# Start-up of the first projection: finer loads, hi/lo split and matmul order of the first contraction tile, with fewer warm-up matmuls

A Trainium2 kernel in raw Bass, reviewed for correctness before it was run.

## The reference

~~~python
import numpy as np
import jax
import jax.numpy as jnp
def _softmax(x, axis=-1):
    return jax.nn.softmax(x, axis=axis)
def _gelu(x):
    return jax.nn.gelu(x, approximate=True)
def _silu(x):
    return jax.nn.silu(x)
def _sigmoid(x):
    return jax.nn.sigmoid(x)
def _layernorm(x, axis=-1, eps=1e-05):
    m = jnp.mean(x, axis=axis, keepdims=True)
    v = jnp.var(x, axis=axis, keepdims=True)
    return (x - m) / jnp.sqrt(v + eps)
def _scatter_add(tgt, idx, src, axis=0):
    return tgt.at[idx].add(src)
def _segment_sum(src, seg, n):
    return jax.ops.segment_sum(src, seg, n)
kernel_name = 'mk_xattn_seq_d1_seqx_r2_aae670'
def setup_inputs(seed: int=0):
    np.random.seed(seed)
    _w = jnp.asarray
    def _rec_inputs():
        import jax
        import jax.numpy as jnp
        _rk = jax.random.key(seed)
        x = -0.000125 + 0.9999 * jax.random.normal(jax.random.fold_in(_rk, 1), (8, 100, 1024), jnp.float32)
        _lenS = 100 - jax.random.randint(jax.random.fold_in(_rk, 7), (8,), 0, max(1, 100 // 4) + 1, jnp.int32)
        _lenS2 = 722 - jax.random.randint(jax.random.fold_in(_rk, 8), (8,), 0, max(1, 722 // 4) + 1, jnp.int32)
        _ctx_1024P = jax.random.normal(jax.random.fold_in(_rk, 11), (8, 16, 512), jnp.float32)
        _ctx_1024c = jax.random.dirichlet(jax.random.fold_in(_rk, 511), 0.3 * jnp.ones((16,), jnp.float32), (8, 722))
        _ctx_1024t = jnp.einsum('bsk,bkd->bsd', _ctx_1024c, _ctx_1024P)
        _ctx_1024t = _ctx_1024t * jax.lax.rsqrt(jnp.mean(jnp.square(_ctx_1024t)) + 1e-12) * 0.953939
        ctx_1024 = 4.13588e-05 + 0.999923 * (_ctx_1024t + 0.3 * jax.random.normal(jax.random.fold_in(_rk, 611), (8, 722, 512), jnp.float32))
        return (x, ctx_1024)
    x, ctx_1024 = _rec_inputs()
    def _L0_xattn_setup():
        import jax, jax.numpy as jnp
        import numpy as np
        EPS = 1e-06
        def _rmsnorm(x, w):
            var = jnp.mean(jnp.square(x), axis=-1, keepdims=True)
            return x * jax.lax.rsqrt(var + EPS) * w
        key = jax.random.key(seed)
        ks = jax.random.split(key, 6)
        B, N, M = (4, 2048, 1024)
        d_model, memory_dim = (1024, 512)
        hidden_states = jax.random.normal(ks[0], (B, N, d_model), dtype=jnp.float32)
        memory = jax.random.normal(ks[1], (B, M, memory_dim), dtype=jnp.float32)
        W_mem = jax.random.normal(ks[2], (d_model, memory_dim), dtype=jnp.float32) / np.sqrt(memory_dim)
        W_gate = jax.random.normal(ks[3], (d_model, 2 * d_model), dtype=jnp.float32) / np.sqrt(2 * d_model)
        b_gate = jax.random.normal(ks[4], (d_model,), dtype=jnp.float32) * 0.01
        norm_w = jnp.ones((d_model,), dtype=jnp.float32)
        return {'hidden_states': hidden_states, 'memory': memory, 'W_mem': W_mem, 'W_gate': W_gate, 'b_gate': b_gate, 'norm_w': norm_w}
    _L0_xattn_all = _L0_xattn_setup()
    _L0_xattn_in = {k: v for k, v in _L0_xattn_all.items() if k in ('W_mem', 'W_gate', 'b_gate', 'norm_w')}
    del _L0_xattn_all
    return {'x': x, 'ctx_1024': ctx_1024, 'L0_xattn_W_mem': _L0_xattn_in['W_mem'], 'L0_xattn_W_gate': _L0_xattn_in['W_gate'], 'L0_xattn_b_gate': _L0_xattn_in['b_gate'], 'L0_xattn_norm_w': _L0_xattn_in['norm_w']}
def reference(x, ctx_1024, L0_xattn_W_mem, L0_xattn_W_gate, L0_xattn_b_gate, L0_xattn_norm_w):
    import jax
    import jax.numpy as jnp
    def _L0_xattn_ref(hidden_states, memory, W_mem, W_gate, b_gate, norm_w):
        import jax, jax.numpy as jnp
        import numpy as np
        EPS = 1e-06
        def _rmsnorm(x, w):
            var = jnp.mean(jnp.square(x), axis=-1, keepdims=True)
            return x * jax.lax.rsqrt(var + EPS) * w
        D = hidden_states.shape[-1]
        memory_proj = jnp.einsum('bme,de->bmd', memory, W_mem)
        scores = jnp.einsum('bnd,bmd->bnm', hidden_states, memory_proj) / jnp.sqrt(jnp.float32(D))
        attn = jax.nn.softmax(scores, axis=-1)
        memory_context = jnp.einsum('bnm,bmd->bnd', attn, memory_proj)
        gate_input = jnp.concatenate([hidden_states, memory_context], axis=-1)
        gate = jax.nn.sigmoid(jnp.einsum('bnf,df->bnd', gate_input, W_gate) + b_gate)
        fused = hidden_states + gate * memory_context
        return _rmsnorm(fused, norm_w)
    x = _L0_xattn_ref(x, ctx_1024, L0_xattn_W_mem, L0_xattn_W_gate, L0_xattn_b_gate, L0_xattn_norm_w)
    return x
_drawn_inputs = setup_inputs
def setup_inputs(seed=0):
    import zlib
    import numpy as np
    out = dict(_drawn_inputs(seed))
    spreads = {'L0_xattn_norm_w': (1.0, 0.2)}
    factors = {'L0_xattn_b_gate': 50.344}
    for name, (base, spread) in spreads.items():
        noise = np.random.default_rng([zlib.crc32(name.encode()), seed]).standard_normal(out[name].shape)
        drawn = base * np.exp(spread * noise) if base else spread * noise
        out[name] = jnp.asarray(drawn.astype(out[name].dtype))
    for name, factor in factors.items():
        out[name] = (out[name] * factor).astype(out[name].dtype)
    return out
~~~

## The kernel before

This version passed the check below.

Parts that the change does not touch are left out, as marked.

~~~python
from contextlib import ExitStack
import concourse.bass as bass
from concourse import mybir
B, N, D = 8, 100, 1024
M, C = 722, 512
P = 128
R = B * N
H = R // 2
KD, KC = D // P, C // P
MT = M // P
ML = M - MT * P
SPILL, REST = 42, ML - 42
MH = M // 2
BANK = 512
WB = KD * P
EPS = 1e-6
WARM_UP = 31
FIRST, ROWS = 416, R - P
SLICES = ((FIRST, FIRST + P), (FIRST + P, ROWS))
GROUPS = ((0, 3), (3, 6), (6, 8))
TURNED = 512
FC = TURNED // 4
Q = 32
J_MEM = 0
J_GX = J_MEM + KD // 2
J_MC = J_GX + KD
J_G2 = J_MC + KD // 2
STEPS = [(0, 0, FIRST), (1, 0, FIRST), (0, FIRST, ROWS)] + [(t, 0, FIRST) for t in range(2, KD)] \
    + [(t, FIRST, ROWS) for t in range(1, KD)]
NT = len(STEPS)
LAST = NT + len(GROUPS) - 1
END0 = STEPS.index((KD - 1, 0, FIRST))
SPLIT_AT = {n: n + 2 for n in range(KD - 2)}
def build(nc, xT, x_last, ctxT, ctxN, w_mem, w_gate_x, w_mem_t, w_gate_mc, b_gate, norm_w, norm_row, outT, out_rows):
    F32, F32R = mybir.dt.float32, mybir.dt.float32r
    ALU, ACT, AX = mybir.AluOpType, mybir.ActivationFunctionType, mybir.AxisListType
    top = ExitStack()
    with top:
        def sb(scope, name, shape, dt=F32):
            return scope.enter_context(nc.sbuf_tensor(name, shape, dt))
        def sem(name):
            return top.enter_context(nc.semaphore(name))
        act_hi = sb(top, "act_hi", [P, KD, R], F32R)
        act_lo = sb(top, "act_lo", [P, KD, R], F32R)
        q_hi = sb(top, "q_hi", [P, KC, R], F32R)
        q_lo = sb(top, "q_lo", [P, KC, R], F32R)
        acc = sb(top, "acc", [P, KD, R])
        w_stage = sb(top, "w_stage", [P, 2, WB])
        w_turn = [sb(top, f"w_turn_{part}", [P, 2 * WB], F32R) for part in ("hi", "lo")]
        ident = sb(top, "ident", [P, P])
# ... lines 51 to 86 left out
        rms_rows = nc.dram_tensor("rms_rows", (FC, 4), F32, kind="Internal").ap()
        gx_mem, mc_mem = (nc.dram_tensor(name, (P, D), F32, kind="Internal").ap() for name in ("gx_mem", "mc_mem"))
# ... lines 89 to 91 left out
        gate_hi, gate_lo = ([a[part][:, i * WB:(i + 1) * WB] for a, n in homes for i in range(n)] for part in range(2))
        w_hi, w_lo = ([a[:, i * WB:(i + 1) * WB] for i in range(2)] for a in w_turn)
        w_groups = [[a[part][:, 0:n * WB].rearrange("p (t c) -> p t c", t=n) for part in range(2)] for a, n in homes]
        fused_rows, norm_rows = w_stage[:, 0, :], w_stage[:, 1, :]
        gx_blocks, mc_blocks = gate_square.rearrange("p a r -> p (a r)")[:, 0:D], w_stage[:, 1, :]
        turned_sum = rms_all[:, :]
        row_out = x_again.rearrange("p k r -> p (k r)")[:, 0:D]
        ps = top.enter_context(nc.psum_tensor("ps", [P, 8 * BANK], F32))
        def bank(i, cols, rows=P, at=0):
            return ps[0:rows, i * BANK + at:i * BANK + at + cols]
        scores = ps[0:N, 0:2 * (BANK + 1)].rearrange("p (h m) -> p h m", h=2)[:, :, 0:MH]
        GXB, PTB, PTB5, PCB = 2, 4, 5, 6
        G2B = 4
        MEANS, RMS = 6, 7
        def late_mean(i):
            return bank(MEANS, 1, P, 2 * Q + i)
        def last_rows(a, i):
            t0, t1 = GROUPS[i]
            return a[:, t0:t1, ROWS:R]
        def group_cols(n):
            t0, t1 = GROUPS[n - NT]
            return slice(t0 * P, t1 * P)
        def in_tiles(cols):
            return cols.rearrange("p (t c) -> p t c", c=P)
        def gate_bank(n):
            if n >= NT:
                t0, t1 = GROUPS[n - NT]
                return bank(G2B + n % 2, (t1 - t0) * P)
            r0, r1 = STEPS[n][1:]
            return bank(G2B + n % 2, r1 - r0)
        x_in = [sem(f"x_in{k}") for k in range(KD)]
        x_second_in, second_hi_done, second_lo_done = sem("x_second_in"), sem("second_hi_done"), sem("second_lo_done")
        x_first_in, w_first_in = sem("x_first_in"), [sem(f"w_first_in{i}") for i in range(2)]
        w_in = [sem(f"w_in{s}") for s in range(2)]
        ct_in = [sem(f"ct_in{s}") for s in range(2)]
        cn_in = [sem(f"cn_in{s}") for s in range(2)]
        const_in = sem("const_in")
        xa_in = sem("xa_in")
        stored = sem("stored")
        x_hi_done, x_lo_done = sem("x_hi_done"), sem("x_lo_done")
        w_hi_done, w_lo_done = sem("w_hi_done"), sem("w_lo_done")
        first_hi_done, first_lo_done = sem("first_hi_done"), sem("first_lo_done")
        ct_hi_done, ct_lo_done = sem("ct_hi_done"), sem("ct_lo_done")
        cn_hi_done, cn_lo_done = sem("cn_hi_done"), sem("cn_lo_done")
        spare_zeroed, low_rows_set, hi_sign_set = sem("spare_zeroed"), sem("low_rows_set"), sem("hi_sign_set")
        cn_end_in, pt_moved = sem("cn_end_in"), sem("pt_moved")
        q_hi_done, q_lo_done = sem("q_hi_done"), sem("q_lo_done")
        pt_hi_done, pt_lo_done = sem("pt_hi_done"), sem("pt_lo_done")
        at_hi_done, at_lo_done = sem("at_hi_done"), sem("at_lo_done")
        mc_lo_done = sem("mc_lo_done")
        w_used = sem("w_used")
        q_made = sem("q_made")
        scores_made = sem("scores_made")
        probsT_made = sem("probsT_made")
# ... lines 146 to 181 left out
        def _(sp):
            def load_x(k):
                sp.dma_start(acc[:, k, :], xT[k * P:(k + 1) * P, :]).then_inc(x_in[k], 16)
            def load_w(j, src, slot):
                if not isinstance(j, int) or j >= 2:
                    sp.wait_ge(w_lo_done, j - 1)
                sp.dma_start(w_stage[:, slot, :], src).then_inc(w_in[slot], 16)
            def load_ctxT(b, first=False):
                for s in range(2):
                    if not first:
                        sp.wait_ge(ct_lo_done, 2 * b - 1 + s)
                    sp.dma_start(ct_stage[:, 2 * s:2 * s + 2, :],
# ... lines 194 to 200 left out
            def move_pt(b):
# ... lines 202 to 204 left out
                sp.dma_start(pt_lo[ML:ML + REST, MT, :].bitcast(F32),
                             pt_hi[SPILL:ML, MT, :].bitcast(F32)).then_inc(pt_moved, 16)
            def load_ctx(b, first=False):
                if not first:
                    sp.wait_ge(cn_lo_done, 2 * b - 1)
                sp.dma_start(cn_stage[:, 0:3, :], cn_rows[bass.ds(b * M, 3 * P), :]
                             .rearrange("(t p) c -> p t c", p=P)).then_inc(cn_in[0], 16)
                if not first:
                    move_pt(b - 1)
                    sp.wait_ge(cn_lo_done, 2 * b)
                sp.dma_start(cn_stage[:, 3:MT, :], cn_rows[bass.ds(b * M + 3 * P, (MT - 3) * P), :]
                             .rearrange("(t p) c -> p t c", p=P)).then_inc(cn_in[1], 16)
                at = b * M + MT * P
                if first:
                    sp.wait_ge(spare_zeroed, 1)
                for a, n in ((0, ML - 2), (ML - 2, 2)):
                    sp.dma_start(cn_stage[a:a + n, MT:MT + 2, :], cn_rows[at + a:at + a + n, :].unsqueeze(1)
                                 .to_broadcast([n, 2, C])).then_inc(cn_end_in, 16)
                sp.dma_start(cn_stage[ML:ML + SPILL, MT, :], cn_rows[at:at + SPILL, :]).then_inc(cn_end_in, 16)
                sp.dma_start(cn_stage[ML:ML + REST, MT + 1, :],
                             cn_rows[at + SPILL:at + ML, :]).then_inc(cn_end_in, 16)
            sp.dma_start(acc[:, 0, 0:H], xT[0:P, 0:H]).then_inc(x_first_in, 16)
            for i in range(2):
                cols = slice(i * C // 2, (i + 1) * C // 2)
                sp.dma_start(w_stage[:, 0, cols], w_mem[0][:, cols]).then_inc(w_first_in[i], 16)
            sp.dma_start(acc[:, 0, H:R], xT[0:P, H:R]).then_inc(x_in[0], 16)
            sp.dma_start(w_stage[:, 0, C:WB], w_mem[0][:, C:WB]).then_inc(w_in[0], 16)
            sp.dma_start(acc[:, 1, 0:H], xT[P:2 * P, 0:H]).then_inc(x_second_in, 16)
            sp.dma_start(acc[:, 1, H:R], xT[P:2 * P, H:R]).then_inc(x_in[1], 16)
            load_x(2)
            load_w(1, w_mem[1], 1)
            load_x(3)
            load_x(4)
            load_x(5)
            load_w(2, w_mem[2], 0)
            load_x(6)
            load_x(7)
            load_w(3, w_mem[3], 1)
            load_ctxT(0, first=True)
            load_ctx(0, first=True)
            sp.dma_start(bias_t[:, :], b_gate).then_inc(const_in, 16)
            sp.dma_start(norm_t[:, :], norm_w).then_inc(const_in, 16)
            load_w(J_GX, w_gate_x[0], 0)
            load_w(J_GX + 1, w_gate_x[1], 1)
            def ahead(b, slot):
                load_w(J_GX + 2 + b, wgx_rows[bass.ds((b + 2) * P, P), :], slot)
# ... lines 251 to 262 left out
            sp.wait_ge(mc_made, 1)
            sp.dma_start(x_again[:, :, :], xT.rearrange("(k p) r -> p k r", p=P)[:, :, 0:ROWS]).then_inc(xa_in, 16)
            sp.wait_ge(gx_turned, 1)
            blocks_out(gx_mem, gx_blocks, gx_out)
            for t in range(1, KD):
                load_w(J_G2 + t, w_gate_mc[t], t % 2)
                if t == 3:
                    sp.wait_ge(gx_out, 16 * P // Q)
                    sp.dma_start(acc[:, :, ROWS:R], in_tiles(gx_mem)).then_inc(gx_rows_in, 16)
            sp.wait_ge(w_lo_done, J_G2 + KD)
            sp.dma_start(fused_rows, x_last).then_inc(rows_in, 16)
# ... lines 274 to 282 left out
            for k in range(0, KD, 2):
                sp.wait_ge(out_done, k + 2)
                sp.dma_start(out_v[:, k:k + 2, 0:FIRST], acc[:, k:k + 2, 0:FIRST]).then_inc(stored, 16)
            for k in range(0, KD, 2):
                sp.wait_ge(out_done, KD + k + 2)
                sp.dma_start(out_v[:, k:k + 2, FIRST:ROWS], acc[:, k:k + 2, FIRST:ROWS]).then_inc(stored, 16)
            for i in range(2):
                half = slice(i * D // 2, (i + 1) * D // 2)
                sp.wait_ge(row_left, i + 1)
                sp.wait_ge(row_right, i + 1)
                sp.dma_start(out_rows[:, half], row_out[:, half]).then_inc(stored, 16)
            sp.wait_ge(stored, 16 * (KD + 2))
        @block.tensor
        def _(pe):
            def three(outs, weight, stream, first, last, onto=False):
                (wh, wl), done = weight, None
                for wgt, part in ((wh, 0), (wh, 1), (wl, 0)):
                    for h, o in enumerate(outs):
                        done = nc.tensor.matmul(o, wgt, stream[h][part],
                                                start=first and wgt is wh and part == 0,
                                                stop=last and wgt is wl, skip_group_check=onto)
                return done
            def w_tile(slot, i):
                return w_hi[slot][:, i * P:(i + 1) * P], w_lo[slot][:, i * P:(i + 1) * P]
            def halves(hi, lo, k):
                return [(hi[:, k, h * H:(h + 1) * H], lo[:, k, h * H:(h + 1) * H]) for h in range(2)]
            ones = nc.const_aps.tensor(1.0, [P, 1], mybir.dt.bfloat16).to_broadcast([P, P])
            for _ in range(WARM_UP):
                nc.tensor.matmul(bank(7, P), ones, ones, start=True, stop=True)
            for k in range(KD):
                last_k = k == KD - 1
                if k == 0:
                    (xh, xl), pairs = halves(act_hi, act_lo, 0)[0], [(c, w_tile(0, c)) for c in range(KC)]
                    for first in (0, 2):
                        pe.wait_ge(first_hi_done, 2 + first // 2)
                        for c, (wh, _) in pairs[first:first + 2]:
                            nc.tensor.matmul(bank(c, H), wh, xh, start=True, stop=False)
                        pe.wait_ge(first_lo_done, 1)
                        for c, (wh, _) in pairs[first:first + 2]:
                            nc.tensor.matmul(bank(c, H), wh, xl, start=False, stop=False)
                        pe.wait_ge(first_lo_done, 2 + first // 2)
                        for c, (_, wl) in pairs[first:first + 2]:
                            nc.tensor.matmul(bank(c, H), wl, xh, start=False, stop=False)
                    (xh, xl) = halves(act_hi, act_lo, 0)[1]
                    pe.wait_ge(x_hi_done, 1)
                    for c, (wh, _) in pairs:
                        nc.tensor.matmul(bank(c + 4, H), wh, xh, start=True, stop=False)
                    for c, (_, wl) in pairs:
                        nc.tensor.matmul(bank(c + 4, H), wl, xh, start=False, stop=False)
                    pe.wait_ge(x_lo_done, 1)
                    for c, (wh, _) in pairs:
                        nc.tensor.matmul(bank(c + 4, H), wh, xl, start=False, stop=False)
                    continue
                if k == 1:
                    pe.wait_ge(w_lo_done, 1)
                    pe.wait_ge(second_lo_done, 1)
                    for c in range(KC):
                        three([bank(c, H)], w_tile(0, KC + c), halves(act_hi, act_lo, 1)[:1], False, False)
                    pe.wait_ge(x_lo_done, 2)
                    for c in range(KC):
                        done = three([bank(c + 4, H)], w_tile(0, KC + c), halves(act_hi, act_lo, 1)[1:], False, False)
                    done.then_inc(w_used, 1)
                    continue
                if k % 2 == 0:
                    pe.wait_ge(w_lo_done, k // 2 + 1)
                pe.wait_ge(x_lo_done, k + 1)
                if not last_k:
                    for c in range(KC):
                        done = three([bank(c, H), bank(c + 4, H)], w_tile(k // 2 % 2, k % 2 * 4 + c),
                                     halves(act_hi, act_lo, k), False, False)
                else:
                    for h in range(2):
                        for c in range(KC):
                            done = three([bank(c + 4 * h, H)], w_tile(k // 2 % 2, k % 2 * 4 + c),
                                         halves(act_hi, act_lo, k)[h:h + 1], False, True)
                            if (h, c) != (1, KC - 1):
                                done.then_inc(q_made, 1)
                if k % 2 == 1:
                    done.then_inc(w_used, 1)
            def gate_x(slot, k0, k1):
                for k in range(k0, k1):
                    last = three([bank(GXB, H), bank(GXB + 1, H)], w_tile(slot, k),
                                 halves(act_hi, act_lo, k), k == 0, k == KD - 1)
                return last
            def step(b, slot, cuts):
                def fill(i):
                    if cuts[i] < cuts[i + 1]:
                        last = gate_x(slot, cuts[i], cuts[i + 1])
                        if cuts[i + 1] == KD:
                            last.then_inc(w_used, 1)
                if cuts[1] > 0:
                    pe.wait_ge(w_lo_done, J_GX + 1 + b)
                    fill(0)
                pe.wait_ge(ct_lo_done, 2 * b + 2)
                pe.wait_ge(q_lo_done, KC if b < B // 2 else 2 * KC)
                for h in range(2):
                    at = h * (MH - 1)
                    for k in range(KC):
                        for lhs, rhs, part in ((q_hi, ct_hi, 0), (q_hi, ct_lo, 1), (q_lo, ct_hi, 2)):
                            done = nc.tensor.matmul(bank(h, MH + 1, N), lhs[:, k, b * N:(b + 1) * N],
                                                    rhs[:, k, at:at + MH + 1],
                                                    start=k == 0 and part == 0,
# ... lines 385 to 391 left out
                for t in range(MT + 1):
                    rows = P if t < MT else ML
                    o = bank(PTB, N, P, t * N) if t < MT else bank(PTB5, N, ML, KC * N)
                    done = nc.tensor.transpose(o, probs[:, t * P:t * P + rows], ident[0:N, 0:N])
                done.then_inc(probsT_made, 1)
                fill(2)
                pe.wait_ge(pt_lo_done, b + 1)
                for t in range(MT):
                    if t in (0, 3):
                        pe.wait_ge(cn_lo_done, 2 * b + 1 + t // 3)
                    for lhs, rhs, part in ((pt_hi, cn_hi, 0), (pt_hi, cn_lo, 1), (pt_lo, cn_hi, 2)):
                        nc.tensor.matmul(bank(PCB, C, N), lhs[:, t, :], rhs[:, t, :],
                                         start=t == 0 and part == 0, stop=False)
                pe.wait_ge(pt_moved, 32 * (b + 1))
                for i, (lhs, rows) in enumerate(((pt_hi, ML + SPILL), (pt_lo, ML + REST))):
                    done = nc.tensor.matmul(bank(PCB, C, N), lhs[0:rows, MT, :], cn_hi[0:rows, MT + i, :],
                                            start=False, stop=i == 1)
                done.then_inc(pc_made, 1)
                fill(3)
                pe.wait_ge(pc_scaled, b + 1)
                for c in range(KC):
                    done = nc.tensor.transpose(bank(PTB5, N, P, c * N), pc[:, c * P:(c + 1) * P],
                                               ident[0:N, 0:N])
                done.then_inc(pcT_made, 1)
# ... lines 416 to 458 left out
            def gate_rows(n, after=None, work=None):
                pe.wait_ge(seeded, n - 1)
                for k in range(KD):
                    xh, xl = act_hi[:, k, ROWS:R], act_lo[:, k, ROWS:R]
                    wh, wl = (a[:, :, k * P:(k + 1) * P] for a in w_groups[n - NT])
                    for act_part, w_part in ((xh, wh), (xh, wl), (xl, wh)):
                        done = nc.tensor.matmul(in_tiles(gate_bank(n)), act_part, w_part,
                                                start=False, stop=k == KD - 1 and act_part is xl,
                                                skip_group_check=True)
                    if k == after:
                        work()
                done.then_inc(gate_made, 1)
            def means_second():
                pe.wait_ge(summed, NT)
                for i, (a, b) in enumerate(SLICES):
                    done = nc.tensor.matmul(late_mean(i), square_sum[:, a:b], mean_w[:, :], start=True, stop=True)
                done.then_inc(late_mean_made, 1)
            def turn_roots():
                pe.wait_ge(late_rooted, 1)
                for i in range(len(SLICES)):
                    done = nc.tensor.transpose(bank(RMS, P, P, i * P), rms_late[:, i:i + 1].to_broadcast([P, P]),
                                               ident[:, :])
                done.then_inc(rms_turned, 1)
# ... lines 482 to 490 left out
        def _(act):
            def split_w(j, slot, free=None, hi=None):
# ... lines 493 to 495 left out
                elif not isinstance(j, int) or j >= 2:
                    act.wait_ge(w_used, j - 1)
                hi = w_hi[slot] if hi is None else hi
                nc.scalar.activation(hi[:, :], w_stage[:, slot, :], ACT.Copy).then_inc(w_hi_done, 1)
            def split_x(k):
                act.wait_ge(x_in[k], 16)
                nc.scalar.activation(act_hi[:, k, :], acc[:, k, :], ACT.Copy).then_inc(x_hi_done, 1)
            def split_ctxT(b):
                if not isinstance(b, int) or b > 0:
                    act.wait_ge(scores_made, 2 * b)
                for s in range(2):
                    act.wait_ge(ct_in[s], 16 * b + 16)
                    nc.scalar.activation(ct_hi[:, 2 * s:2 * s + 2, :], ct_stage[:, 2 * s:2 * s + 2, :],
                                         ACT.Copy).then_inc(ct_hi_done, 1)
            def split_ctx(b, part):
                if part == 0:
                    if not isinstance(b, int) or b > 0:
                        act.wait_ge(pc_made, b)
                    act.wait_ge(cn_in[0], 16 * b + 16)
                    nc.scalar.activation(cn_hi[:, 0:3, :], cn_stage[:, 0:3, :], ACT.Copy).then_inc(cn_hi_done, 1)
                else:
                    act.wait_ge(cn_in[1], 16 * b + 16)
                    nc.scalar.activation(cn_hi[:, 3:MT, :], cn_stage[:, 3:MT, :], ACT.Copy)
                    act.wait_ge(cn_end_in, 64 * b + 64)
                    act.wait_ge(hi_sign_set, 1)
                    rows = slice(0, ML + SPILL)
                    nc.scalar.activation(cn_hi[rows, MT:MT + 2, :], cn_stage[rows, MT:MT + 2, :], ACT.Copy,
                                         scale=hi_sign[rows, :]).then_inc(cn_hi_done, 1)
            act.wait_ge(x_first_in, 16)
            nc.scalar.activation(act_hi[:, 0, 0:H], acc[:, 0, 0:H], ACT.Copy).then_inc(first_hi_done, 1)
            for i in range(2):
                cols = slice(i * C // 2, (i + 1) * C // 2)
                act.wait_ge(w_first_in[i], 16)
                nc.scalar.activation(w_hi[0][:, cols], w_stage[:, 0, cols], ACT.Copy).then_inc(first_hi_done, 1)
            act.wait_ge(x_in[0], 16)
            nc.scalar.activation(act_hi[:, 0, H:R], acc[:, 0, H:R], ACT.Copy).then_inc(x_hi_done, 1)
            act.wait_ge(w_in[0], 16)
            nc.scalar.activation(w_hi[0][:, C:WB], w_stage[:, 0, C:WB], ACT.Copy).then_inc(w_hi_done, 1)
            act.wait_ge(x_second_in, 16)
            nc.scalar.activation(act_hi[:, 1, 0:H], acc[:, 1, 0:H], ACT.Copy).then_inc(second_hi_done, 1)
            act.wait_ge(x_in[1], 16)
            nc.scalar.activation(act_hi[:, 1, H:R], acc[:, 1, H:R], ACT.Copy).then_inc(x_hi_done, 1)
            split_x(2)
            split_w(1, 1)
            split_x(3)
            split_x(4)
            split_w(2, 0)
            split_x(5)
            split_x(6)
            split_x(7)
            split_w(3, 1)
            split_ctxT(0)
            split_ctx(0, 0)
            split_ctx(0, 1)
            split_w(J_GX, 0)
            for h in range(2):
                for c in range(KC):
# ... lines 553 to 556 left out
                    nc.scalar.activation(q_hi[:, c, h * H:(h + 1) * H], bank(c + 4 * h, H),
                                         ACT.Copy).then_inc(q_hi_done, 1)
            def save_gate(b):
                nc.scalar.activation(acc[:, bass.ds(b, 1), 0:H].rearrange("p k r -> p (k r)"), bank(GXB, H),
                                     ACT.Copy).then_inc(gx_saved, 1)
            def step(b, slot, more):
                act.wait_ge(neg_top_set, b + 1)
# ... lines 564 to 570 left out
                nc.scalar.activation(pt_hi[:, 0:MT, :], bank(PTB, MT * N).rearrange("p (t n) -> p t n", n=N),
                                     ACT.Copy)
                nc.scalar.activation(pt_hi[0:ML, MT, :], bank(PTB5, N, ML, KC * N), ACT.Copy).then_inc(pt_hi_done, 1)
                if more:
                    split_ctxT(b + 1)
                act.wait_ge(pc_made, b + 1)
                act.wait_ge(inv_set, b + 1)
                nc.scalar.activation(pc[:, :], bank(PCB, C, N), ACT.Copy,
                                     scale=row_inv[:, :]).then_inc(pc_scaled, 1)
                act.wait_ge(pcT_made, b + 1)
                if more:
                    save_gate(b)
                nc.scalar.activation(q_hi[:, :, bass.ds(b * N, N)],
                                     bank(PTB5, KC * N).rearrange("p (c n) -> p c n", n=N),
                                     ACT.Copy).then_inc(at_hi_done, 1)
                if not more:
                    act.wait_ge(w_used, J_GX + 1 + b)
# ... lines 588 to 595 left out
            def mc_tile(k, u):
# ... lines 597 to 600 left out
                nc.scalar.activation(mc[:, bass.ds(k, 1), :].rearrange("p k (h r) -> p (k h) r", h=2), src,
                                     ACT.Copy).then_inc(mc_saved, 1)
            def split_gate_w(t):
                split_w(J_G2 + t, t % 2, (mc_made, 1 if t < 3 else KD), gate_hi[t])
# ... lines 605 to 625 left out
            def seed(n):
                act.wait_ge(gate_done, n - 1)
                if n >= NT:
                    act.wait_ge(gx_rows_in, 16)
                    nc.scalar.activation(in_tiles(gate_bank(n)), last_rows(acc, n - NT), ACT.Copy).then_inc(seeded, 1)
                    return
                t, r0, r1 = STEPS[n]
                nc.scalar.activation(gate_bank(n), acc[:, t, r0:r1], ACT.Copy).then_inc(seeded, 1)
            def weigh(n):
                t, r0, r1 = STEPS[n]
                nc.scalar.activation(acc[:, t, r0:r1], acc[:, t, r0:r1], ACT.Copy,
                                     scale=norm_t[:, t:t + 1]).then_inc(weighted, 1)
            def finish(n):
                act.wait_ge(fused, n + 1)
                if n >= NT:
                    act.wait_ge(summed, min(n - 1, NT))
                    cols = group_cols(n)
                    nc.scalar.activation(square[:, n % 2, 0:cols.stop - cols.start], fused_rows[:, cols], ACT.Square,
                                         scale=float(D) ** -0.5,
                                         accum_out=last_mean[:, n - NT:n - NT + 1]).then_inc(squared, 1)
                    return
                t, r0, r1 = STEPS[n]
                if n >= 2:
                    act.wait_ge(summed, n - 1)
                nc.scalar.activation(square[:, n % 2, 0:r1 - r0], acc[:, t, r0:r1], ACT.Square).then_inc(squared, 1)
                act.wait_ge(squared, n + 1)
                weigh(n)
            act.wait_ge(gx_saved, 2 * B)
            act.wait_ge(gx_out, 16 * P // Q)
            for n in range(LAST + 1):
                if n in SPLIT_AT:
                    split_gate_w(SPLIT_AT[n])
                early = n == END0 + 1 or n >= NT
                if early:
                    finish(n - 1)
                sigmoid(n)
                if n + 2 <= LAST:
                    seed(n + 2)
                if n > 0 and not early:
                    finish(n - 1)
            finish(LAST)
            for i in range(2):
                left = slice(i * D // 2, i * D // 2 + D // 4)
                if i == 0:
                    act.wait_ge(last_rooted, 1)
                act.wait_ge(rows_weighted, i + 2)
                nc.scalar.activation(row_out[:, left], row_out[:, left], ACT.Copy,
                                     scale=rms_last[:, :]).then_inc(row_left, 1)
        @block.vector
        def _(dve):
            def minus(out, whole, hi):
                return nc.vector.tensor_tensor(out, whole, hi.bitcast(F32), ALU.subtract)
            def split_w(j, slot, home=None):
                dve.wait_ge(w_hi_done, j + 1)
                hi, lo = (w_hi[slot], w_lo[slot]) if home is None else home
                minus(lo[:, :], w_stage[:, slot, :], hi[:, :]).then_inc(w_lo_done, 1)
            def split_x(k):
                dve.wait_ge(x_hi_done, k + 1)
                minus(act_lo[:, k, :], acc[:, k, :], act_hi[:, k, :]).then_inc(x_lo_done, 1)
            def split_ctxT(b):
                for s in range(2):
                    dve.wait_ge(ct_hi_done, 2 * b + s + 1)
                    minus(ct_lo[:, 2 * s:2 * s + 2, :], ct_stage[:, 2 * s:2 * s + 2, :],
                          ct_hi[:, 2 * s:2 * s + 2, :]).then_inc(ct_lo_done, 1)
            def split_ctx(b, part):
                dve.wait_ge(cn_hi_done, 2 * b + part + 1)
                if part == 0:
                    minus(cn_lo[:, 0:3, :], cn_stage[:, 0:3, :], cn_hi[:, 0:3, :]).then_inc(cn_lo_done, 1)
                else:
                    minus(cn_lo[:, 3:MT, :], cn_stage[:, 3:MT, :], cn_hi[:, 3:MT, :])
                    packed = cn_hi[0:ML + SPILL, MT:MT + 2, :]
                    nc.vector.scalar_tensor_tensor(packed, cn_stage[0:ML + SPILL, MT:MT + 2, :],
                                                   low_rows[0:ML + SPILL, :], packed.bitcast(F32), ALU.mult,
                                                   ALU.subtract).then_inc(cn_lo_done, 1)
            dve.wait_ge(first_hi_done, 1)
            minus(act_lo[:, 0, 0:H], acc[:, 0, 0:H], act_hi[:, 0, 0:H]).then_inc(first_lo_done, 1)
            for i in range(2):
                cols = slice(i * C // 2, (i + 1) * C // 2)
                dve.wait_ge(first_hi_done, i + 2)
                minus(w_lo[0][:, cols], w_stage[:, 0, cols], w_hi[0][:, cols]).then_inc(first_lo_done, 1)
            dve.wait_ge(x_hi_done, 1)
            minus(act_lo[:, 0, H:R], acc[:, 0, H:R], act_hi[:, 0, H:R]).then_inc(x_lo_done, 1)
            dve.wait_ge(w_hi_done, 1)
            minus(w_lo[0][:, C:WB], w_stage[:, 0, C:WB], w_hi[0][:, C:WB]).then_inc(w_lo_done, 1)
            dve.wait_ge(second_hi_done, 1)
            minus(act_lo[:, 1, 0:H], acc[:, 1, 0:H], act_hi[:, 1, 0:H]).then_inc(second_lo_done, 1)
            dve.wait_ge(x_hi_done, 2)
            minus(act_lo[:, 1, H:R], acc[:, 1, H:R], act_hi[:, 1, H:R]).then_inc(x_lo_done, 1)
            split_x(2)
            split_w(1, 1)
            split_x(3)
            split_x(4)
            split_w(2, 0)
            split_x(5)
            split_x(6)
            split_x(7)
            split_w(3, 1)
            dve.wait_ge(consts_set, 1)
            nc.vector.reduce_sum(low_rows[:, :], ident[:, ML:P], AX.X).then_inc(low_rows_set, 1)
            dve.wait_ge(low_rows_set, 1)
            nc.vector.tensor_scalar(hi_sign[:, :], low_rows[:, :], 2.0, -1.0, ALU.mult, ALU.add)\
# ... lines 727 to 731 left out
            for h in range(2):
                for c in range(KC):
                    dve.wait_ge(q_hi_done, h * KC + c + 1)
                    done = minus(q_lo[:, c, h * H:(h + 1) * H], bank(c + 4 * h, H),
                                 q_hi[:, c, h * H:(h + 1) * H]).then_inc(q_lo_done, 1)
            def save_gate(b):
                dve.wait_ge(w_used, J_GX + 1 + b)
                nc.vector.tensor_copy(acc[:, bass.ds(b, 1), H:R].rearrange("p k r -> p (k r)"),
                                      bank(GXB + 1, H)).then_inc(gx_saved, 1)
            def step(b, slot, more):
# ... lines 742 to 750 left out
                dve.wait_ge(pt_hi_done, b + 1)
                minus(pt_lo[:, 0:MT, :], bank(PTB, MT * N).rearrange("p (t n) -> p t n", n=N), pt_hi[:, 0:MT, :])
                minus(pt_lo[0:ML, MT, :], bank(PTB5, N, ML, KC * N), pt_hi[0:ML, MT, :]).then_inc(pt_lo_done, 1)
                if not isinstance(b, int) or b > 0:
                    split_ctx(b, 1)
# ... lines 756 to 759 left out
                dve.wait_ge(at_hi_done, b + 1)
                minus(q_lo[:, :, bass.ds(b * N, N)], bank(PTB5, KC * N).rearrange("p (c n) -> p c n", n=N),
                      q_hi[:, :, bass.ds(b * N, N)]).then_inc(at_lo_done, 1)
                if not more:
# ... lines 764 to 778 left out
            def turn_gx():
# ... lines 780 to 784 left out
                dve.wait_ge(biased, 1)
                nc.vector.transpose(in_tiles(gx_blocks), rows).then_inc(gx_turned, 1)
            def mc_tile(k, u):
                dve.wait_ge(mc_saved, k + 1)
# ... lines 789 to 804 left out
            def sum_squares(n):
                rows = square_sum[:, slice(*STEPS[n][1:])]
                dve.wait_ge(squared, n + 1)
                if n > 0:
                    dve.wait_ge(summed, n)
                nc.vector.tensor_tensor(rows, rows, square[:, n % 2, 0:rows.shape[1]], ALU.add).then_inc(summed, 1)
            def gate_sum(n):
                t, r0, r1 = STEPS[n]
# ... lines 813 to 825 left out
            def output(k):
                rows = acc[:, k, 0:FIRST]
                nc.vector.tensor_tensor(rows, rows, rms_all[:, 0:FIRST], ALU.mult).then_inc(out_done, 1)
            def output_second(k):
                rows = acc[:, k, FIRST:ROWS]
                nc.vector.tensor_tensor(rows, rows, bank(RMS, ROWS - FIRST), ALU.mult).then_inc(out_done, 1)
            def turn_mc():
                dve.wait_ge(mc_saved, KD)
# ... lines 834 to 839 left out
            def rows_fuse(n):
                cols = group_cols(n)
                dve.wait_ge(gated, n + 1)
                nc.vector.tensor_tensor(fused_rows[:, cols], gate[:, n % 2, 0:cols.stop - cols.start],
                                        fused_rows[:, cols], ALU.add).then_inc(fused, 1)
            def rows_weigh(n):
                cols = group_cols(n)
# ... lines 847 to 939 left out
def kernel(x, ctx_1024, L0_xattn_W_mem, L0_xattn_W_gate, L0_xattn_b_gate, L0_xattn_norm_w):
# ... lines 941 to 960 left out
    args = [nc.dram_tensor(k, v.shape, mybir.dt.from_np(v.dtype), kind="ExternalInput").ap()
            for k, v in arrays.items()]
    out = nc.dram_tensor("outT", (D, ROWS), mybir.dt.float32, kind="ExternalOutput").ap()
    out_rows = nc.dram_tensor("out_rows", (R - ROWS, D), mybir.dt.float32, kind="ExternalOutput").ap()
# ... lines 965 to 968 left out
~~~

## The change

The change aims to let TensorE begin real work sooner. The left half of the first x tile arrives in two 200-column pieces, and the first 256 weight columns are loaded from the ScalarE queue alongside the SP loads. VectorE makes the high part of that weight piece while ScalarE makes the high parts of x. TensorE then starts on banks 0 and 1 with the first 200 columns and fills the other 200 as they arrive, so fewer warm-up matmuls are needed.

~~~diff
--- before.py
+++ after.py
@@ -13,9 +13,9 @@
 MH = M // 2
 BANK = 512
 WB = KD * P
 EPS = 1e-6
-WARM_UP = 31
+WARM_UP = 24
 FIRST, ROWS = 416, R - P
 SLICES = ((FIRST, FIRST + P), (FIRST + P, ROWS))
 GROUPS = ((0, 3), (3, 6), (6, 8))
 TURNED = 512
@@ -120,9 +120,10 @@
             r0, r1 = STEPS[n][1:]
             return bank(G2B + n % 2, r1 - r0)
         x_in = [sem(f"x_in{k}") for k in range(KD)]
         x_second_in, second_hi_done, second_lo_done = sem("x_second_in"), sem("second_hi_done"), sem("second_lo_done")
-        x_first_in, w_first_in = sem("x_first_in"), [sem(f"w_first_in{i}") for i in range(2)]
+        x_first_in, w_first_in = [sem(f"x_first_in{i}") for i in range(2)], [sem(f"w_first_in{i}") for i in range(2)]
+        quarter_hi_done = sem("quarter_hi_done")
         w_in = [sem(f"w_in{s}") for s in range(2)]
         ct_in = [sem(f"ct_in{s}") for s in range(2)]
         cn_in = [sem(f"cn_in{s}") for s in range(2)]
         const_in = sem("const_in")
@@ -222,12 +223,12 @@
                                  .to_broadcast([n, 2, C])).then_inc(cn_end_in, 16)
                 sp.dma_start(cn_stage[ML:ML + SPILL, MT, :], cn_rows[at:at + SPILL, :]).then_inc(cn_end_in, 16)
                 sp.dma_start(cn_stage[ML:ML + REST, MT + 1, :],
                              cn_rows[at + SPILL:at + ML, :]).then_inc(cn_end_in, 16)
-            sp.dma_start(acc[:, 0, 0:H], xT[0:P, 0:H]).then_inc(x_first_in, 16)
             for i in range(2):
-                cols = slice(i * C // 2, (i + 1) * C // 2)
-                sp.dma_start(w_stage[:, 0, cols], w_mem[0][:, cols]).then_inc(w_first_in[i], 16)
+                rows = slice(i * H // 2, (i + 1) * H // 2)
+                sp.dma_start(acc[:, 0, rows], xT[0:P, rows]).then_inc(x_first_in[i], 16)
+            sp.dma_start(w_stage[:, 0, C // 2:C], w_mem[0][:, C // 2:C]).then_inc(w_first_in[1], 16)
             sp.dma_start(acc[:, 0, H:R], xT[0:P, H:R]).then_inc(x_in[0], 16)
             sp.dma_start(w_stage[:, 0, C:WB], w_mem[0][:, C:WB]).then_inc(w_in[0], 16)
             sp.dma_start(acc[:, 1, 0:H], xT[P:2 * P, 0:H]).then_inc(x_second_in, 16)
             sp.dma_start(acc[:, 1, H:R], xT[P:2 * P, H:R]).then_inc(x_in[1], 16)
@@ -311,51 +312,74 @@
                 nc.tensor.matmul(bank(7, P), ones, ones, start=True, stop=True)
             for k in range(KD):
                 last_k = k == KD - 1
                 if k == 0:
-                    (xh, xl), pairs = halves(act_hi, act_lo, 0)[0], [(c, w_tile(0, c)) for c in range(KC)]
-                    for first in (0, 2):
-                        pe.wait_ge(first_hi_done, 2 + first // 2)
-                        for c, (wh, _) in pairs[first:first + 2]:
-                            nc.tensor.matmul(bank(c, H), wh, xh, start=True, stop=False)
-                        pe.wait_ge(first_lo_done, 1)
-                        for c, (wh, _) in pairs[first:first + 2]:
-                            nc.tensor.matmul(bank(c, H), wh, xl, start=False, stop=False)
-                        pe.wait_ge(first_lo_done, 2 + first // 2)
-                        for c, (_, wl) in pairs[first:first + 2]:
-                            nc.tensor.matmul(bank(c, H), wl, xh, start=False, stop=False)
+                    pairs = [(c, w_tile(0, c)) for c in range(KC)]
+                    early = [(act_hi[:, 0, a:a + H // 2], act_lo[:, 0, a:a + H // 2]) for a in (0, H // 2)]
+                    def left(c, i):
+                        return bank(c, H // 2, P, i * H // 2)
+                    (xh, xl) = early[0]
+                    pe.wait_ge(quarter_hi_done, 1)
+                    pe.wait_ge(first_hi_done, 1)
+                    for c, (wh, _) in pairs[0:2]:
+                        nc.tensor.matmul(left(c, 0), wh, xh, start=True, stop=False, skip_group_check=True)
+                    pe.wait_ge(first_lo_done, 1)
+                    for c, (wh, _) in pairs[0:2]:
+                        nc.tensor.matmul(left(c, 0), wh, xl, start=False, stop=False, skip_group_check=True)
+                    pe.wait_ge(first_lo_done, 2)
+                    for c, (_, wl) in pairs[0:2]:
+                        nc.tensor.matmul(left(c, 0), wl, xh, start=False, stop=False, skip_group_check=True)
+                    (xh, xl) = early[1]
+                    pe.wait_ge(first_hi_done, 2)
+                    for c, (wh, _) in pairs[0:2]:
+                        nc.tensor.matmul(left(c, 1), wh, xh, start=False, stop=False, skip_group_check=True)
+                    for c, (_, wl) in pairs[0:2]:
+                        nc.tensor.matmul(left(c, 1), wl, xh, start=False, stop=False, skip_group_check=True)
+                    pe.wait_ge(first_lo_done, 3)
+                    for c, (wh, _) in pairs[0:2]:
+                        nc.tensor.matmul(left(c, 1), wh, xl, start=False, stop=False, skip_group_check=True)
+                    (xh, xl) = halves(act_hi, act_lo, 0)[0]
+                    pe.wait_ge(first_hi_done, 3)
+                    for c, (wh, _) in pairs[2:KC]:
+                        nc.tensor.matmul(bank(c, H), wh, xh, start=True, stop=False, skip_group_check=True)
+                    for c, (wh, _) in pairs[2:KC]:
+                        nc.tensor.matmul(bank(c, H), wh, xl, start=False, stop=False, skip_group_check=True)
+                    pe.wait_ge(first_lo_done, 4)
+                    for c, (_, wl) in pairs[2:KC]:
+                        nc.tensor.matmul(bank(c, H), wl, xh, start=False, stop=False, skip_group_check=True)
                     (xh, xl) = halves(act_hi, act_lo, 0)[1]
                     pe.wait_ge(x_hi_done, 1)
                     for c, (wh, _) in pairs:
-                        nc.tensor.matmul(bank(c + 4, H), wh, xh, start=True, stop=False)
+                        nc.tensor.matmul(bank(c + 4, H), wh, xh, start=True, stop=False, skip_group_check=True)
                     for c, (_, wl) in pairs:
-                        nc.tensor.matmul(bank(c + 4, H), wl, xh, start=False, stop=False)
+                        nc.tensor.matmul(bank(c + 4, H), wl, xh, start=False, stop=False, skip_group_check=True)
                     pe.wait_ge(x_lo_done, 1)
                     for c, (wh, _) in pairs:
-                        nc.tensor.matmul(bank(c + 4, H), wh, xl, start=False, stop=False)
+                        nc.tensor.matmul(bank(c + 4, H), wh, xl, start=False, stop=False, skip_group_check=True)
                     continue
                 if k == 1:
                     pe.wait_ge(w_lo_done, 1)
                     pe.wait_ge(second_lo_done, 1)
                     for c in range(KC):
-                        three([bank(c, H)], w_tile(0, KC + c), halves(act_hi, act_lo, 1)[:1], False, False)
+                        three([bank(c, H)], w_tile(0, KC + c), halves(act_hi, act_lo, 1)[:1], False, False, onto=True)
                     pe.wait_ge(x_lo_done, 2)
                     for c in range(KC):
-                        done = three([bank(c + 4, H)], w_tile(0, KC + c), halves(act_hi, act_lo, 1)[1:], False, False)
+                        done = three([bank(c + 4, H)], w_tile(0, KC + c), halves(act_hi, act_lo, 1)[1:], False, False,
+                                     onto=True)
                     done.then_inc(w_used, 1)
                     continue
                 if k % 2 == 0:
                     pe.wait_ge(w_lo_done, k // 2 + 1)
                 pe.wait_ge(x_lo_done, k + 1)
                 if not last_k:
                     for c in range(KC):
                         done = three([bank(c, H), bank(c + 4, H)], w_tile(k // 2 % 2, k % 2 * 4 + c),
-                                     halves(act_hi, act_lo, k), False, False)
+                                     halves(act_hi, act_lo, k), False, False, onto=True)
                 else:
                     for h in range(2):
                         for c in range(KC):
                             done = three([bank(c + 4 * h, H)], w_tile(k // 2 % 2, k % 2 * 4 + c),
-                                         halves(act_hi, act_lo, k)[h:h + 1], False, True)
+                                         halves(act_hi, act_lo, k)[h:h + 1], False, True, onto=True)
                             if (h, c) != (1, KC - 1):
                                 done.then_inc(q_made, 1)
                 if k % 2 == 1:
                     done.then_inc(w_used, 1)
@@ -520,14 +544,15 @@
                     act.wait_ge(hi_sign_set, 1)
                     rows = slice(0, ML + SPILL)
                     nc.scalar.activation(cn_hi[rows, MT:MT + 2, :], cn_stage[rows, MT:MT + 2, :], ACT.Copy,
                                          scale=hi_sign[rows, :]).then_inc(cn_hi_done, 1)
-            act.wait_ge(x_first_in, 16)
-            nc.scalar.activation(act_hi[:, 0, 0:H], acc[:, 0, 0:H], ACT.Copy).then_inc(first_hi_done, 1)
+            act.dma_start(w_stage[:, 0, 0:C // 2], w_mem[0][:, 0:C // 2]).then_inc(w_first_in[0], 16)
             for i in range(2):
-                cols = slice(i * C // 2, (i + 1) * C // 2)
-                act.wait_ge(w_first_in[i], 16)
-                nc.scalar.activation(w_hi[0][:, cols], w_stage[:, 0, cols], ACT.Copy).then_inc(first_hi_done, 1)
+                rows = slice(i * H // 2, (i + 1) * H // 2)
+                act.wait_ge(x_first_in[i], 16)
+                nc.scalar.activation(act_hi[:, 0, rows], acc[:, 0, rows], ACT.Copy).then_inc(first_hi_done, 1)
+            act.wait_ge(w_first_in[1], 16)
+            nc.scalar.activation(w_hi[0][:, C // 2:C], w_stage[:, 0, C // 2:C], ACT.Copy).then_inc(first_hi_done, 1)
             act.wait_ge(x_in[0], 16)
             nc.scalar.activation(act_hi[:, 0, H:R], acc[:, 0, H:R], ACT.Copy).then_inc(x_hi_done, 1)
             act.wait_ge(w_in[0], 16)
             nc.scalar.activation(w_hi[0][:, C:WB], w_stage[:, 0, C:WB], ACT.Copy).then_inc(w_hi_done, 1)
@@ -696,14 +721,19 @@
                     packed = cn_hi[0:ML + SPILL, MT:MT + 2, :]
                     nc.vector.scalar_tensor_tensor(packed, cn_stage[0:ML + SPILL, MT:MT + 2, :],
                                                    low_rows[0:ML + SPILL, :], packed.bitcast(F32), ALU.mult,
                                                    ALU.subtract).then_inc(cn_lo_done, 1)
+            half, quarter = H // 2, C // 2
+            dve.wait_ge(w_first_in[0], 16)
+            nc.vector.tensor_copy(w_hi[0][:, 0:quarter], w_stage[:, 0, 0:quarter]).then_inc(quarter_hi_done, 1)
             dve.wait_ge(first_hi_done, 1)
-            minus(act_lo[:, 0, 0:H], acc[:, 0, 0:H], act_hi[:, 0, 0:H]).then_inc(first_lo_done, 1)
-            for i in range(2):
-                cols = slice(i * C // 2, (i + 1) * C // 2)
-                dve.wait_ge(first_hi_done, i + 2)
-                minus(w_lo[0][:, cols], w_stage[:, 0, cols], w_hi[0][:, cols]).then_inc(first_lo_done, 1)
+            minus(act_lo[:, 0, 0:half], acc[:, 0, 0:half], act_hi[:, 0, 0:half]).then_inc(first_lo_done, 1)
+            dve.wait_ge(quarter_hi_done, 1)
+            minus(w_lo[0][:, 0:quarter], w_stage[:, 0, 0:quarter], w_hi[0][:, 0:quarter]).then_inc(first_lo_done, 1)
+            dve.wait_ge(first_hi_done, 2)
+            minus(act_lo[:, 0, half:H], acc[:, 0, half:H], act_hi[:, 0, half:H]).then_inc(first_lo_done, 1)
+            dve.wait_ge(first_hi_done, 3)
+            minus(w_lo[0][:, quarter:C], w_stage[:, 0, quarter:C], w_hi[0][:, quarter:C]).then_inc(first_lo_done, 1)
             dve.wait_ge(x_hi_done, 1)
             minus(act_lo[:, 0, H:R], acc[:, 0, H:R], act_hi[:, 0, H:R]).then_inc(x_lo_done, 1)
             dve.wait_ge(w_hi_done, 1)
             minus(w_lo[0][:, C:WB], w_stage[:, 0, C:WB], w_hi[0][:, C:WB]).then_inc(w_lo_done, 1)
~~~

## The check

The check is the build for the chip, then a run in the instruction-level simulator with its race detector on. The run must end, and the outputs must be finite and agree with the reference within bounds. The ways it can end:

A. it passes
B. a data race: two accesses to the same memory (SBUF, PSUM or DRAM) that nothing orders, a PSUM bank conflict among them
C. a semaphore race: a wait that different increments can meet, or an increment or clear that is not ordered with a wait and can change what the wait sees
D. deadlock or hang: instructions wait on each other for ever, whether the build finds the cycle, the simulator stops, or the run times out
E. NaN or inf turns up in an output or on the way
F. wrong values: finite, but they differ from the reference by more than the check allows
G. a read of memory that was never written or still holds another tile's data, or an access out of bounds
H. the build refuses the kernel: no space, an operand or instruction that the hardware rules do not allow, or a check of the builder such as low-precision accumulation
I. the chip stops the program with an error

## The review, before the run

**PSUM written-bits, banks 0 and 1 (least trusted place).** `left(c, 0)` covers columns 0–199 and `left(c, 1)` covers columns 200–399 of the same bank.
- Only the first `wh, xh` matmul on `left(c, 0)` has `start=True`. The Trainium skill's PSUM page says such a matmul clears the bits of the whole 2 KiB bank on the quadrants it writes. It then sets bits only for its own columns.
- The first matmul on `left(c, 1)` has `start=False`. It finds clear bits on 200–399 and overwrites, and the next two products add.
- A second `start=True` there would have cleared the bits of the first 200 columns, and k=1 would then have overwritten that partial sum. The code avoids this.
- At k=1, `bank(c, H)` finds bits set on all 400 columns and accumulates.
- The warm-up touches only bank 7, which restarts with `start=True` at `bank(c + 4, H)`. Twenty-four or 31 repeats make no difference to values.

**Group check.** The group opens on 200 columns and closes on 400. Every matmul of the projection now carries `skip_group_check=True`, or `onto=True` through `three`. `stop=True` still falls on the full `bank(c + 4 * h, H)` before `q_made`. Later users of these banks open with their own start or seed, and the final bit state equals the old one.

**first_hi_done.** ScalarE gives three increments in program order: x piece 0, x piece 1, weight columns 256–511. TensorE and VectorE wait for 1, 2 and 3 in that meaning.

**first_lo_done.** VectorE gives four increments: `act_lo` 0–199, `w_lo` 0–255, `act_lo` 200–399, `w_lo` 256–511.
- TensorE waits for 1 before `xl` piece 0 and for 2 before `wl`.
- It waits for 3 before `xl` piece 1 and for 4 before the second `wl` pair.
- Banks 2 and 3 use `xl` over all 400 columns after 3 has been seen, so both pieces are covered.
- The right half needs all of `w_lo[0][:, 0:C]`, which 4 covers.

**quarter_hi_done.** One increment from `nc.vector.tensor_copy(w_hi[0][:, 0:quarter], ...)`. TensorE waits before its first real matmul, and VectorE waits before `minus` reads the value back.

**DMA semaphores.** `x_first_in[0]`, `x_first_in[1]`, `w_first_in[0]` and `w_first_in[1]` each take one DMA of 16 and one wait for 16. The columns written, 0–199/200–399 of x and 0–255/256–511 of w, meet without gap or overlap. ScalarE no longer waits on `w_first_in[0]`, and it does not read those columns in this phase.

**Reuse of w_stage slot 0.** `load_w(2, w_mem[2], 0)` waits for `w_lo_done >= 1`. That increment follows both VectorE reads of columns 0–255. VectorE itself waited on the ScalarE-issued DMA, so the two DMA writes from different queues are ordered.

**Reuse of w_hi[0].** VectorE now writes part of a buffer that ScalarE rewrites in `split_w(2, 0)`. ScalarE waits there for `w_used >= 1`, raised by TensorE at k=1. TensorE had waited on `quarter_hi_done` and on `first_lo_done` 2, so both VectorE's write and its read-back come first.

**Deadlock.** The ScalarE DMA is issued with no wait and the SP loads have none before them. For the first tile VectorE waits only on DMA, ScalarE and its own earlier `quarter_hi_done`, and ScalarE only on DMA. There is no cycle.

**Dtypes and legality.** `tensor_copy` writes an F32R tile from F32. `minus` already produces F32R on VectorE, so the output dtype is established. If the copy rounded differently from ScalarE, `lo` is computed from the actual `hi`, so the sum stays consistent. A 200-column output at byte 800 lies inside its 2 KiB bank and is aligned. DMA issue from ScalarE is an ordinary hardware queue. Two more semaphores are unlikely to reach the limit.

**Names.** `half`, `quarter`, `early` and `left` are local to their engine functions. A clash with omitted lines is possible but unlikely.

**Residual doubts.** These are how the simulator models `start` with the group check skipped, and the F32R copy on VectorE.

Chances: A 0.89, B 0.03, C 0.01, D 0.01, E 0.01, F 0.02, G 0.01, H 0.02, I 0.00.

Forecast: A

## The result

The version passed the check. It also gave the right result on a Trainium2 chip.

## Which parts matter

Each of these was run through the same check:

- the change without its part at lines 315 to 334 (from `(xh, xl), pairs = halves(act_hi, act_lo, 0)[0], [(c, w_tile(0, c)) for`) of the kernel before: failed with a data race ("RaceCondition: Single-core race (core 0) / READ(w_turn_hi) without proper synchronization with prior op WRITE(w_turn_hi) which is DVE instruction #1, but this READ is only synchronized with DVE instructions through #0. / Prior Instruction I-2618 : DVE TensorCopy wait:S[w_first_in0]>=16 out=[dt.float32r@w_turn_hi_set:[[2048, 128], [1, 256]]] in=[dt.float32@w_stage_set:[[2048, 128], [1, 256]]]  update:S[quarter_hi_done]++1")

## Why

The check passed and the chip gave the right result. The riskiest places hold for these reasons.

**High part of the first weight piece.** Before the change, ScalarE wrote all of `w_hi[0][:, 0:C]`, and `first_hi_done` covered it. Now VectorE writes columns 0–255 with `nc.vector.tensor_copy(w_hi[0][:, 0:quarter], w_stage[:, 0, 0:quarter]).then_inc(quarter_hi_done, 1)`. The first real matmuls read `w_tile(0, 0)` and `w_tile(0, 1)`, which are those columns. What orders the read behind the write is `pe.wait_ge(quarter_hi_done, 1)` in the new k=0 block.

The run with the k=0 block left as it was decides this. It kept the new producers, and it failed with a race on `w_turn_hi` against the `DVE TensorCopy` whose update is `quarter_hi_done`. The old block opens with `pe.wait_ge(first_hi_done, 2 + first // 2)`, a wait for 2. In the new numbering, 2 means that the second x piece has its high part. No VectorE write stands behind that count. The wait is met, but it guards the wrong data.

**Renumbered counts.** `first_hi_done` now means x piece 0, x piece 1, weight columns 256–511. `first_lo_done` means `act_lo` 0–199, `w_lo` 0–255, `act_lo` 200–399, `w_lo` 256–511. The new TensorE waits of 1, 2, 3 and 1, 2, 3, 4 follow these meanings.

By count, the old block would have had two more faults. After `first_lo_done` 1 it reads `xl` over 400 columns when only 200 are made. After `first_lo_done` 3 it reads `w_lo` 256–511, which comes with 4. These did not get their own run; the printed message names only the weight race.

**Written-bits of banks 0 and 1.** Only the first product on `left(c, 0)` has `start=True`. The first on `left(c, 1)` has `start=False` in the same bank, so it overwrites where the bits are clear, and later products add. With `start=True` there, the bits of columns 0–199 would be cleared. The k=1 matmul on `bank(c, H)` would then overwrite that partial sum and give wrong values (not run).

**Reuse.** `split_w(2, 0)` on ScalarE waits on `w_used`. TensorE raises it at k=1, after it has seen `quarter_hi_done` and all of `first_lo_done`. The next load over those columns of `w_stage` slot 0, `load_w(2, w_mem[2], 0)`, waits for `w_lo_done` at 1, which VectorE raises after its reads of the first weight piece.

**Not settled.** No run shows whether `skip_group_check=True` is needed on every matmul that carries it. No run shows what the lower `WARM_UP` does to the time. Nor was VectorE's own `dve.wait_ge(quarter_hi_done, 1)` tried without its line.

## On a chip

The chip run was correct, so the partial-bank start and the VectorE copy into a float32r tile held there, at least in that run. This agrees with the Trainium skill's PSUM page, where a start clears bits and not data, over the whole bank on the quadrants written. One correct chip run does not by itself prove the ordering; that rests on the waits in the code and on the race detector's pass.

## The review in hindsight

The forecast of a pass was right. The steps that decided it were the lists of what each increment of `first_hi_done` and `first_lo_done` now stands for, together with the line that TensorE waits on `quarter_hi_done` "before its first real matmul". The run with the old TensorE block failed at exactly that dependence.

The runs do not test the ranking of the risks. The review called the written-bits of banks 0 and 1 the "least trusted place" and gave `quarter_hi_done` a paragraph of two sentences. The run with a part left out showed that the write moved from ScalarE to VectorE is a real dependence that the older waits do not cover. The written-bits argument agrees with the pass, but no run tested a wrong start flag.

The residual doubt about the float32r copy on VectorE did not come true in the check or on the chip.

## What to carry to other kernels

When a write moves to another engine, find every reader of those bytes and name the wait that now covers the new writer. A wait on the old semaphore can still be met while it guards something else, as the race in the run above shows. When increments are split or reordered, write down what each count stands for and check each consumer against that list. When column pieces of one PSUM bank, on the same partitions, are accumulated at the same time, put the start only on the first matmul issued there, because a start clears the written-bits of the whole bank on the quadrants it writes.
